# A change to a kernel

A Trainium2 kernel in Tile for eight cores. Each change is traced through the code before it is run; then its result is given, and at the end why.

## The inputs

The reference program's inputs, by name, type and shape, before any split over the cores:

~~~text
L0_attn_x: bfloat16 [8, 512, 128]
L0_ffn_gate_weight: bfloat16 [64, 128]
L0_ffn_e_bias: bfloat16 [64]
L0_ffn_w1: bfloat16 [64, 64, 128]
L0_ffn_w2: bfloat16 [64, 128, 64]
L0_ffn_w3: bfloat16 [64, 64, 128]
L0_ffn_shared_gate: bfloat16 [128, 128]
L0_ffn_shared_up: bfloat16 [128, 128]
L0_ffn_shared_down: bfloat16 [128, 128]
~~~

## The kernel

This version passes the check below.

~~~python
import ml_dtypes
import numpy as np
import concourse.bass as bass
from concourse import mybir
BF = mybir.dt.bfloat16
FP16 = mybir.dt.float16
F32 = mybir.dt.float32
ACT = mybir.ActivationFunctionType
ALU = mybir.AluOpType
AX = mybir.AxisListType
GROUPS = [list(range(8))]
def input_shard_spec():
    a = ("core_a", "core_b", "hbm")
    return {
        "L0_attn_x": (a, None, None),
        "L0_ffn_w1": (a, None, None),
        "L0_ffn_w2": (a, None, None),
        "L0_ffn_w3": (a, None, None),
    }
def kernel(tc, ins, outs):
    nc = tc.nc
    x, gate, ebias = ins["L0_attn_x"], ins["L0_ffn_gate_weight"], ins["L0_ffn_e_bias"]
    w1, w2, w3 = ins["L0_ffn_w1"], ins["L0_ffn_w2"], ins["L0_ffn_w3"]
    sg, su, sd = ins["L0_ffn_shared_gate"], ins["L0_ffn_shared_up"], ins["L0_ffn_shared_down"]
    out = outs[0]
    bf = ml_dtypes.bfloat16
    ident = np.eye(128, dtype=np.float32)
    p = np.arange(128)
    before = (p[:, None] < p[None, :]).astype(np.float32)
    cb_np = np.concatenate([before] * 3 + [before + ident] * 4, axis=1).astype(bf)
    tiny = np.broadcast_to(-(np.arange(64) + 1) * 1e-20, (128, 64)).astype(np.float32)
    hmask = (p[:, None] // 8 == np.arange(16)[None, :]).astype(np.float32)
    ca_np = np.concatenate([ident.astype(bf), hmask.view(bf), hmask.astype(bf)], axis=1)
    cf_np = np.concatenate([tiny, ident], axis=1).astype(np.float32)
    lt_np = -(np.arange(9)[None, :] < np.arange(8)[:, None]).astype(np.float32)
    lt_np[:, 8] = 128.5
    ca_d = nc.inline_tensor(ca_np, name="ca_tab")
    cb_d = nc.inline_tensor(cb_np, name="cb_tab")
    cf_d = nc.inline_tensor(cf_np, name="cf_tab")
    lt_d = nc.inline_tensor(lt_np, name="lt_tab")
    wk_d = [nc.dram_tensor(f"wk_dram{t}", [2, 32, 256], BF) for t in range(2)]
    xh_d = nc.dram_tensor("xh_dram", [16, 512, 8], BF)
    from contextlib import ExitStack
    BANK = 2048
    with ExitStack() as es:
        cp = es.enter_context(tc.sbuf_pool(name="const", bufs=1))
        wp = es.enter_context(tc.sbuf_pool(name="work", bufs=2))
        fb = es.enter_context(tc.sbuf_pool(name="fb", bufs=1))
        pp = es.enter_context(tc.psum_pool(name="pp", bufs=1))
        def ptile(shape, dt, tag, bank, bufs=1):
            return pp.tile(shape, dt, name=tag, tag=tag, offset=bank * BANK, bufs=bufs)
        def rt(shape, dt=F32):
            return ptile(shape, dt, f"rt{flip[0]}", 7 - flip[0])
        flip = [0]
        nmh = cp.tile([128, 1], F32, name="nmh")
        nc.gpsimd.memset(nmh[:], -0.5)
        euler = cp.tile([128, 1], F32, name="euler")
        nc.gpsimd.memset(euler[:], float(np.e))
        zero = cp.tile([128, 512], BF, name="zero")
        nc.vector.memset(zero[:], 0.0)
        def warm(n, width=512):
            pz = ptile([128, 512], F32, "po", 6)
            for _ in range(n):
                nc.tensor.matmul(pz[:, 0:width], zero[:, 0:128], zero[:, 0:width], start=True, stop=True)
        ones = cp.tile([128, 1], BF, name="ones")
        nc.gpsimd.memset(ones[:], 1.0)
        mean_w = cp.tile([128, 1], BF, name="mean_w")
        nc.gpsimd.memset(mean_w[:], 1.0 / 512)
        xm = cp.tile([128, 4, 16, 128], BF, name="xm")
        nc.vector.memset(xm[:, 0, 8:16], 0.0)
        nc.vector.memset(xm[:, 1], 0.0)
        nc.gpsimd.memset(xm[:, 2:4], 0.0)
        warm(5)
        ca = cp.tile([128, 176], BF, name="ca")
        nc.scalar.dma_start(out=ca[:], in_=ca_d[:, :])
        x_sb = cp.tile([128, 4, 128], BF, name="x_sb")
        nc.sync.dma_start(out=x_sb[:], in_=x[0].rearrange("(p k) d -> p k d", k=4))
        cf = cp.tile([128, 192], F32, name="cf")
        nc.sync.dma_start(out=cf[:], in_=cf_d[:, :])
        idb = ca[:, 0:128]
        hmb = ca[:, 160:176]
        hm = ca[:, 128:160].bitcast(F32)
        tiny_t, idf = cf[:, 0:64], cf[:, 64:192]
        graw = cp.tile([64, 128], BF, name="graw")
        nc.sync.dma_start(out=graw[:], in_=gate[:, :])
        w13raw = cp.tile([128, 2, 4, 128], BF, name="w13raw")
        w2raw = cp.tile([128, 8, 64], BF, name="w2raw")
        nc.sync.dma_start(out=w13raw[:, 0], in_=w1.rearrange("e f h -> (e f) h").rearrange("(q p) h -> p q h", p=128))
        nc.sync.dma_start(out=w13raw[:, 1], in_=w3.rearrange("e f h -> (e f) h").rearrange("(q p) h -> p q h", p=128))
        nc.sync.dma_start(out=w2raw[:], in_=w2.rearrange("e h f -> h e f"))
        eb_b = cp.tile([128, 64], BF, name="eb_b")
        nc.sync.dma_start(out=eb_b[:], in_=ebias[:].unsqueeze(0).broadcast_to([128, 64]))
        sraw = cp.tile([128, 3, 128], BF, name="sraw")
        nc.sync.dma_start(out=sraw[:, 0], in_=sg[:, :])
        nc.sync.dma_start(out=sraw[:, 1], in_=su[:, :])
        nc.sync.dma_start(out=sraw[:, 2], in_=sd[:, :])
        cb = cp.tile([128, 896], BF, name="cb")
        nc.sync.dma_start(out=cb[:], in_=cb_d[:, 0:896])
        ust = cb[:, 0:896]
        pid = nc.sync.partition_id()
        lt = cp.tile([64, 9], F32, name="lt")
        nc.sync.dma_start(out=lt[:], in_=lt_d[bass.ds(pid, 1), :].broadcast_to([64, 9]))
        xT = cp.tile([128, 512], BF, name="xT")
        pts2 = [ptile([128, 256], BF, "tt", 4, 2) for _ in range(2)]
        for k in range(4):
            nc.tensor.transpose(pts2[k // 2][:, (k % 2) * 128 : (k % 2 + 1) * 128], x_sb[:, k], idb)
        pmu = rt([128, 1])
        for k in range(4):
            nc.tensor.matmul(pmu[:], x_sb[:, k], mean_w[:], start=(k == 0), stop=(k == 3))
        nc.vector.tensor_copy(xT[:, 0:256], pts2[0][:])
        nc.scalar.copy(xT[:, 256:512], pts2[1][:])
        wbc = cp.tile([128, 2, 32, 256], BF, name="wbc")
        spare = wbc[:].rearrange("p t j c -> p (t j c)").rearrange("p (a b) -> p a b", b=512)
        xsq = spare[:, 31]
        nc.scalar.activation(xsq, xT[:], ACT.Square)
        def mask(eng, s, h):
            eng.tensor_scalar(xm[:, s, h], xT[:, s * 128 : (s + 1) * 128], hm[:, h : h + 1], None, ALU.mult)
        for h in list(range(8, 16)) + list(range(8)):
            s0 = 0 if h >= 8 else 1
            nc.sync.dma_start(
                out=xm[8 * h : 8 * h + 8, s0:4, h],
                in_=xT[8 * h : 8 * h + 8, s0 * 128 : 512].rearrange("p (s t) -> p s t", t=128),
            )
        for h in range(2):
            mask(nc.vector, 0, h)
        warm(2)
        musum = cp.tile([128, 1], F32, name="musum")
        muf = cp.tile([128, 16], F32, name="muf")
        mub = cp.tile([128, 2, 16], BF, name="mub")
        nc.vector.tensor_copy(musum[:], pmu[:])
        nc.vector.tensor_scalar(muf[:], hm, musum[:], None, ALU.mult)
        nc.vector.tensor_copy(mub[:, 0], muf[:])
        nc.vector.tensor_tensor(mub[:, 1], muf[:], mub[:, 0], ALU.subtract)
        mu2 = cp.tile([128, 16], BF, name="mu2")
        nc.gpsimd.tensor_tensor(mu2[:], mub[:, 0], mub[:, 0], ALU.mult)
        for h in range(2, 8):
            mask(nc.vector, 0, h)
        scr = spare[:, 24:30].bitcast(F32).rearrange("p (c a) b -> p c (a b)", a=2)
        sco, prd, slow = scr[:, 0], scr[:, 1], scr[:, 2].rearrange("p (s d) -> p s d", s=4)
        bad = cp.tile([128, 64], BF, name="bad")
        badr = cp.tile([128, 1], BF, name="badr")
        c156 = cp.tile([128, 128], BF, name="c156")
        nc.gpsimd.memset(c156[:], 156.0)
        flag = cp.tile([128, 1], mybir.dt.int32, name="flag")
        nc.gpsimd.memset(slow, 0.0)
        mone = cp.tile([128, 1], F32, name="mone")
        nc.gpsimd.memset(mone[:], -1.0)
        def range_check(pnrm):
            for k in range(4):
                nc.tensor.matmul(pnrm[:, k], xsq[:, k * 128 : (k + 1) * 128], hmb, start=True, stop=False)
                nc.tensor.matmul(pnrm[:, k], c156[:], mu2[:], start=False, stop=True)
            nc.vector.tensor_scalar(bad[:], pnrm[:].rearrange("p k h -> p (k h)"), 75.0, 0.0, ALU.is_gt, ALU.add, accum_out=badr[:])
        def range_flag():
            pf = rt([128, 1])
            nc.tensor.matmul(pf[:], c156[:], badr[:], start=True, stop=True)
            nc.vector.tensor_copy(flag[:], pf[:])
        def slow_attention():
            rv = nc.gpsimd.value_load(flag[0:1, 0:1], min_val=0, max_val=156 * 128 * 64)
            with tc.If(rv > 0):
                g = nc.gpsimd
                kb = spare[:, 0:8].rearrange("p a (b d) -> p (a b) d", d=8)
                kc = spare[:, 8:24].bitcast(F32).rearrange("p (d a) b -> p d (a b)", a=2)
                def tree(v, n, op):
                    while n > 1:
                        n //= 2
                        if op == ALU.add:
                            g.tensor_tensor(v[..., 0:n], v[..., 0:n], v[..., n : 2 * n], ALU.add)
                        else:
                            g.tensor_tensor(v[..., 0:n], v[..., 0:n], v[..., n : 2 * n], ALU.subtract)
                            g.tensor_scalar(v[..., 0:n], v[..., 0:n], 0.0, None, ALU.max)
                            g.tensor_tensor(v[..., 0:n], v[..., 0:n], v[..., n : 2 * n], ALU.add)
                g.dma_start(out=xh_d.rearrange("h (k p) d -> p k h d", p=128)[:, 0], in_=x_sb[:, 0].rearrange("p (h d) -> p h d", d=8))
                for k in range(1, 4):
                    g.dma_start(out=xh_d.rearrange("h (k p) d -> p k h d", p=128)[:, k], in_=x_sb[:, k].rearrange("p (h d) -> p h d", d=8))
                for h in range(16):
                    g.dma_start(out=kb, in_=xh_d[h : h + 1].broadcast_to([128, 512, 8]))
                    km = fb.tile([128, 8], F32, name="km")
                    g.tensor_copy(kc, kb.rearrange("p k d -> p d k"))
                    tree(kc, 512, ALU.add)
                    g.tensor_scalar(km[:], kc[:, :, 0], 1.0 / 512, None, ALU.mult)
                    g.tensor_tensor(kc, kb.rearrange("p k d -> p d k"), km[:].unsqueeze(2).broadcast_to([128, 8, 512]), ALU.subtract)
                    q = fb.tile([128, 8], F32, name="q")
                    o8 = fb.tile([128, 8], F32, name="o8")
                    for s in range(4):
                        g.tensor_tensor(q[:], x_sb[:, s, h * 8 : h * 8 + 8], km[:], ALU.subtract)
                        g.tensor_scalar(sco, kc[:, 0], q[:, 0:1], None, ALU.mult)
                        for d in range(1, 8):
                            g.tensor_scalar(prd, kc[:, d], q[:, d : d + 1], None, ALU.mult)
                            g.tensor_tensor(sco, sco, prd, ALU.add)
                        g.tensor_copy(prd, sco)
                        tree(prd, 512, ALU.max)
                        g.tensor_scalar(sco, sco, prd[:, 0:1], -87.0, ALU.subtract, ALU.max)
                        g.tensor_tensor(sco, euler[:].broadcast_to([128, 512]), sco, ALU.pow)
                        for d in range(8):
                            g.tensor_tensor(prd, sco, kb[:, :, d], ALU.mult)
                            tree(prd, 512, ALU.add)
                            g.tensor_copy(o8[:, d : d + 1], prd[:, 0:1])
                        tree(sco, 512, ALU.add)
                        g.tensor_tensor(sco[:, 0:1], sco[:, 0:1], mone[:], ALU.pow)
                        g.tensor_scalar(slow[:, s, h * 8 : h * 8 + 8], o8[:], sco[:, 0:1], None, ALU.mult)
        V = cp.tile([128, 64, 9], FP16, name="V")
        ck = cp.tile([128, 64], F32, name="ck")
        PE = {mybir.EngineType.PE}
        def prep_values():
            pkey = rt([128, 4, 16])
            for k in range(4):
                for c in range(2):
                    nc.tensor.matmul(pkey[:, k], xT[:, k * 128 : (k + 1) * 128], mub[:, c], start=(c == 0), stop=(c == 1))
            pnrm = ptile([128, 4, 16], F32, "tt", 4, 2)
            nc.scalar.activation(ck[:], pkey[:].rearrange("p k h -> p (k h)"), ACT.Exp, scale=-1.0)
            nc.vector.tensor_copy(V[:, :, 8], ck[:])
            nc.vector.tensor_tensor(
                V[:, :, 0:8],
                x_sb[:].rearrange("p k (h d) -> p (k h) d", d=8),
                ck[:].unsqueeze(2).broadcast_to([128, 64, 8]),
                ALU.mult,
            )
            range_check(pnrm)
        wmine = cp.tile([128, 3, 512], BF, name="wmine")
        wall = cp.tile([128, 8, 3, 512], BF, name="wall")
        sT = cp.tile([128, 3, 128], BF, name="sT")
        gT = cp.tile([128, 64], F32, name="gT")
        ebp = cp.tile([128, 64], F32, name="ebp")
        def prep_weights():
            for m in range(3):
                ptw = rt([128, 512], BF)
                for q in range(4):
                    src = w13raw[:, m, q] if m < 2 else w2raw[:].rearrange("p e f -> p (e f)")[:, q * 128 : (q + 1) * 128]
                    nc.tensor.transpose(ptw[:, q * 128 : (q + 1) * 128], src, idb)
                    if q == 1:
                        yield
                nc.vector.tensor_copy(wmine[:, m], ptw[:])
                yield
            pts = rt([128, 512], BF)
            for m in range(3):
                nc.tensor.transpose(pts[:, m * 128 : (m + 1) * 128], sraw[:, m], idb)
            nc.tensor.transpose(pts[:, 384:448], graw[:], idb[0:64, 0:64])
            yield
            nc.vector.tensor_copy(sT[:], pts[:, 0:384].rearrange("p (a b) -> p a b", a=3))
            nc.vector.tensor_copy(gT[:], pts[:, 384:448])
            nc.vector.tensor_scalar(ebp[:], eb_b[:], 0.5, None, ALU.add)
            yield
            with tc.collective(replica_groups=GROUPS, shared_outs=[wall[:]], sems=1) as cc:
                (recv,) = cc.sems
                cc.remote_dma_broadcast_einops(
                    wall[:].rearrange("p r m f -> p r (m f)"),
                    wmine[:].rearrange("p m f -> p (m f)"),
                    remote_sem=recv,
                    repeat="R p f -> S p R f",
                )
                yield
                cc.wait_inc(recv, 16, acquire=[wall[:]])
            yield
        x1 = cp.tile([128, 4, 128], F32, name="x1")
        x1T = cp.tile([128, 512], BF, name="x1T")
        Msel = cp.tile([128, 4, 64], BF, name="Msel")
        wTs = cp.tile([64, 512], F32, name="wTs")
        estash = cp.tile([128, 6, 16, 128], BF, name="estash")
        stash_ix = {(1, 0): 0, (2, 0): 1, (3, 0): 2, (2, 1): 3, (3, 1): 4, (3, 2): 5}
        def ln_stats(src):
            st = wp.tile([128, 6], F32, name="st")
            nc.vector.bn_stats(st[:], src)
            return ln_rest(st)
        def ln_rest(st):
            mv = wp.tile([128, 2], F32, name="mv", bufs=3)
            nc.vector.bn_aggr(mv[:], st[:])
            ve = wp.tile([128, 1], F32, name="ve")
            rs = wp.tile([128, 1], F32, name="rs", bufs=3)
            nc.gpsimd.tensor_scalar(ve[:], mv[:, 1:2], 1.0, 1e-5, ALU.mult, ALU.add)
            nc.gpsimd.tensor_tensor(rs[:], ve[:], nmh[:], ALU.pow)
            return mv, rs
        def layernorm(dst, src):
            mv, rs = ln_stats(src)
            nc.vector.tensor_scalar(dst, src, mv[:, 0:1], rs[:], ALU.subtract, ALU.mult)
        units = [(s_, h0, nh) for s_, nh in ((0, 2), (1, 2), (2, 4), (3, 8)) for h0 in range(0, 16, nh)]
        def scores(s, h0, nh):
            nk = 4 - s
            w = nh * 128
            ps = ptile([128, 1024], F32, "S", 0, 2)
            for jj in range(nk):
                for c in range(0, w, 512):
                    c1 = min(w, c + 512)
                    nc.tensor.matmul(
                        ps[:, jj * w + c : jj * w + c1],
                        xT[:, (s + jj) * 128 : (s + jj + 1) * 128],
                        xm[:, s, h0 : h0 + nh].rearrange("p h t -> p (h t)")[:, c:c1],
                        start=True,
                        stop=True,
                    )
            es_t = wp.tile([128, 1024], BF, name="es_t", bufs=5)
            nc.scalar.activation(es_t[:, 0 : nk * w], ps[:, 0 : nk * w], ACT.Exp)
            return es_t
        def keep_transposed(s, h0, nh, es_t):
            nk = 4 - s
            if nk == 1:
                return
            ptt = ptile([128, nk - 1, nh, 128], BF, "tt", 4, 2)
            for jj in range(1, nk):
                for i in range(nh):
                    nc.tensor.transpose(ptt[:, jj - 1, i], es_t[:, (jj * nh + i) * 128 : (jj * nh + i + 1) * 128], idb)
            i0 = stash_ix[(s + 1, s)]
            nc.vector.tensor_copy(estash[:, i0 : i0 + nk - 1, h0 : h0 + nh], ptt[:])
        def pv(s, h0, nh, es_t, po, i0=0, i1=None):
            for i in range(i0, i1 or nh):
                h = h0 + i
                for j in range(4):
                    lhs = (
                        es_t[:, ((j - s) * nh + i) * 128 : ((j - s) * nh + i + 1) * 128]
                        if j >= s
                        else estash[:, stash_ix[(s, j)], h]
                    )
                    nc.tensor.matmul(po[:, h], lhs, V[:, j * 16 + h], start=(j == 0), stop=(j == 3))
        def route(s, po):
            rc = wp.tile([128, 16], F32, name="rc")
            nc.vector.reciprocal(rc[:], po[:, :, 8])
            yield None
            att = wp.tile([128, 128], F32, name="att")
            nc.vector.tensor_tensor(
                att[:].rearrange("p (h d) -> p h d", d=8),
                po[:, :, 0:8],
                rc[:].unsqueeze(2).broadcast_to([128, 16, 8]),
                ALU.mult,
            )
            yield None
            nc.vector.copy_predicated(att[:], flag[:].broadcast_to([128, 128]), slow[:, s])
            yield 0
            ys = wp.tile([128, 128], F32, name="ys", bufs=3)
            nc.vector.tensor_tensor(ys[:], att[:], x_sb[:, s], ALU.add)
            yield None
            st = wp.tile([128, 6], F32, name="st")
            nc.vector.bn_stats(st[:], ys[:])
            yield None
            mv, rs = ln_rest(st)
            yield 1
            nc.vector.tensor_scalar(x1[:, s], ys[:], mv[:, 0:1], rs[:], ALU.subtract, ALU.mult)
            yield 2
            p1 = ptile([128, 128], F32, "gu2", 2) if s == 1 else rt([128, 128])
            nc.tensor.transpose(p1[:], x1[:, s], idf)
            yield 3
            x1Tf = wp.tile([128, 128], F32, name="x1Tf")
            nc.scalar.copy(x1Tf[:], p1[:])
            if s < 2:
                nc.scalar.copy(x1T[:, s * 128 : (s + 1) * 128], p1[:])
            yield 4
            pl = ptile([128, 64], F32, "gu3", 3) if s == 1 else rt([128, 64])
            nc.tensor.matmul(pl[:], x1Tf[:], gT[:], start=True, stop=True)
            th = wp.tile([128, 64], F32, name="th", bufs=4)
            nc.scalar.activation(th[:], pl[:], ACT.Tanh, scale=0.5)
            yield 5
            sc = wp.tile([128, 64], F32, name="sc", bufs=4)
            nc.gpsimd.tensor_scalar(sc[:], th[:], 0.5, 0.5, ALU.mult, ALU.add)
            sfc = wp.tile([128, 64], F32, name="sfc", bufs=3)
            nc.vector.scalar_tensor_tensor(sfc[:], th[:], 0.5, ebp[:], ALU.mult, ALU.add)
            yield None
            m8 = wp.tile([128, 8, 8], F32, name="m8")
            for gidx in range(8):
                nc.vector.max(m8[:, gidx], sfc[:, gidx * 8 : (gidx + 1) * 8])
                yield None
            gs = wp.tile([128, 8], F32, name="gs")
            nc.vector.tensor_tensor(gs[:], m8[:, :, 0], m8[:, :, 1], ALU.add)
            yield None
            gm = wp.tile([128, 8], F32, name="gm")
            nc.vector.max(gm[:], gs[:])
            yield 6
            tmp = wp.tile([128, 64], F32, name="tmp", bufs=4)
            nc.vector.scalar_tensor_tensor(
                tmp[:].rearrange("p (a b) -> p a b", b=8),
                gs[:].unsqueeze(2).broadcast_to([128, 8, 8]),
                gm[:, 3:4],
                sfc[:].rearrange("p (a b) -> p a b", b=8),
                ALU.is_ge,
                ALU.mult,
            )
            yield None
            nc.vector.tensor_tensor(tmp[:], tmp[:], tiny_t, ALU.add)
            yield None
            t8 = wp.tile([128, 8], F32, name="t8", bufs=4)
            nc.vector.max(t8[:], tmp[:])
            yield None
            nc.vector.tensor_scalar(Msel[:, s], tmp[:], t8[:, 7:8], None, ALU.is_ge)
            yield 7
            wu = wp.tile([128, 64], F32, name="wu", bufs=4)
            den = wp.tile([128, 1], F32, name="den", bufs=4)
            nc.vector.scalar_tensor_tensor(wu[:], tmp[:], t8[:, 7:8], sc[:], ALU.is_ge, ALU.mult, accum_out=den[:])
            yield None
            nc.vector.tensor_scalar(den[:], den[:], 1e-20, 0.4, ALU.add, ALU.mult)
            yield None
            nc.vector.reciprocal(den[:], den[:])
            yield None
            (nc.gpsimd if s == 0 else nc.vector).tensor_scalar(wu[:], wu[:], den[:], None, ALU.mult)
            yield 8
            pw = rt([64, 128])
            nc.tensor.transpose(pw[:], wu[:], idf)
            if s >= 2:
                nc.gpsimd.tensor_copy(x1T[:, s * 128 : (s + 1) * 128], x1Tf[:])
            yield 9
            nc.scalar.copy(wTs[:, s * 128 : (s + 1) * 128], pw[:])
            yield 10
        def run(b, stage):
            flip[0] = 1 if b == 3 else 0 if b == 2 else flip[0]
            while done[b] < stage:
                got = next(R[b])
                if got is not None:
                    done[b] = got
        def seq(order):
            for b in map(int, order.replace(" ", "")):
                flip[0] = 1 if b == 3 and done[3] < 7 else 0
                got = next(R[b])
                if got is not None:
                    done[b] = got
        done = {}
        prs = cp.tile([128, 17, 2, 512], BF, name="prs")
        def wtile(j, m):
            return sT[:, m] if j == 32 else wall[:, j // 4, m, (j % 4) * 128 : (j % 4 + 1) * 128]
        ffn_units = [(q, t) for t in range(2) for q in range(17)]
        gu = {}
        def ffn_mm(k, fill=0):
            q, t = ffn_units[k]
            tok = slice(256 * t, 256 * t + 256)
            n = 2 if q < 16 else 1
            pair = []
            for m in range(2):
                bank = 4 + k % 2 if m == 0 else k % 4 if k < 26 else (k - 26) % 3
                pm = ptile([128, 2, 256], F32, f"gu{bank}", bank)
                for _ in range(fill * m):
                    nc.tensor.matmul(pm[:].rearrange("p a b -> p (a b)"), zero[:, 0:128], zero[:], start=True, stop=True)
                for i in range(n):
                    nc.tensor.matmul(pm[:, i], wtile(2 * q + i, m), x1T[:, tok], start=True, stop=True)
                pair.append(pm)
            gu[k] = pair
        halves = {}
        def ffn_silu(k):
            n = 2 if ffn_units[k][0] < 16 else 1
            sl = wp.tile([128, 2, 256], BF, name="sl", bufs=8)
            nc.scalar.activation(sl[:, 0:n], gu[k][0][:, 0:n], ACT.Silu)
            halves[k] = sl
        def ffn_up(k, kind):
            n = 2 if ffn_units[k][0] < 16 else 1
            pu = gu.pop(k)[1]
            if kind != "D":
                ub = wp.tile([128, 2, 256], BF, name="ub", bufs=6)
                nc.scalar.copy(ub[:, 0:n], pu[:, 0:n])
                pu = ub
            halves[k] = halves[k], pu, kind
        def ffn_act(k, kind):
            ffn_silu(k)
            ffn_up(k, kind)
        def ffn_mul(k):
            q, t = ffn_units[k]
            n = 2 if q < 16 else 1
            sl, pu, kind = halves.pop(k)
            (nc.gpsimd if kind == "P" else nc.vector).tensor_tensor(
                prs[:, q, 0:n, 256 * t : 256 * t + 256], pu[:, 0:n], sl[:, 0:n], ALU.mult
            )
        call = cp.tile([64, 9, 1], F32, name="call")
        nc.gpsimd.memset(call[:, 8], 1.0)
        warm_act = cp.tile([128, 1], F32, name="warm_act")
        pws = prep_weights()
        R = {}
        plan = {
            8: [(0, 0)], 9: [(0, 1)], 10: [(0, 2)], 11: [(0, 4)], 12: [(0, 5)], 13: [(0, 6)], 14: [(0, 7)], 15: [(0, 8)],
            16: [(1, 0)], 17: [(1, 1)], 18: [(1, 2), (0, 10)],
        }
        mixed = {mybir.EngineType.PE, mybir.EngineType.Activation, mybir.EngineType.DVE, mybir.EngineType.Pool}
        with tc.manual_schedule(engines=mixed):
            ets = {0: scores(*units[0])}
            ets[1] = scores(*units[1])
            prep_values()
            po = {}
            for n in range(21):
                if n == 5:
                    slow_attention()
                if n + 2 < len(units):
                    ets[n + 2] = scores(*units[n + 2])
                if n < len(units):
                    keep_transposed(*units[n], ets[n])
                if n > 0:
                    u = units[n - 1]
                    if u[1] == 0:
                        flip[0] = u[0] % 2
                        po[u[0]] = ptile([128, 16, 9], F32, f"po{flip[0]}", 6 + flip[0])
                    pv(*u, ets.pop(n - 1), po[u[0]])
                    if n == 1:
                        range_flag()
                    for _ in range({2: 1, 3: 1, 4: 1, 5: 1, 6: 1, 7: 1, 8: 2, 9: 1, 20: 1}.get(n, 0)):
                        next(pws)
                    if units[n][0] != u[0]:
                        R[u[0]], done[u[0]] = route(u[0], po[u[0]]), -1
                for b, stage in plan.get(n, []):
                    run(b, stage)
            def mm(*ks):
                for k in ks:
                    ffn_mm(k)
            flip[0] = 1
            po[3] = ptile([128, 16, 9], F32, "po1", 7)
            R[3], done[3] = route(3, po[3]), -1
            A, M = ffn_act, ffn_mul
            def keep_warm(n, bank):
                pz = ptile([128, 512], F32, f"gu{bank}", bank)
                nc.tensor.matmul(pz[:, 0:n], zero[:, 0:128], zero[:, 0:n], start=True, stop=True)
            pv(*units[20], ets[20], po[3], 0, 3)
            keep_warm(384, 0)
            seq("1")
            pv(*units[20], ets.pop(20), po[3], 3)
            keep_warm(320, 0)
            seq("11")
            nc.scalar.activation(warm_act[:], nmh[:], ACT.Silu)
            pv(*units[21], ets.pop(21), po[3])
            seq("2222 1 2121 3131313")
            mm(0, 1)
            keep_warm(512, 2)
            A(0, "P")
            seq("2")
            seq("2")
            seq("2")
            mm(2)
            ffn_silu(1)
            seq("2")
            ffn_up(1, "P")
            seq("313 11111 3 1 2")
            mm(3)
            seq("3")
            seq("3")
            ffn_silu(2)
            seq("3")
            ffn_mm(4, 1)
            ffn_up(2, "P")
            M(0)
            M(1)
            A(3, "P")
            mm(5)
            M(2)
            A(4, "P")
            seq("21212222 22 22 3 2323323323 33")
            pc = ptile([64, 512], F32, "po", 6)
            def cumsum(s):
                nc.tensor.matmul(pc[:], Msel[:, s], ust[:, 384 - 128 * s : 896 - 128 * s], start=(s == 0), stop=(s == 3))
            cumsum(0)
            cumsum(1)
            mm(6)
            M(3)
            A(5, "P")
            A(6, "D")
            seq("31313131 33")
            pn = ptile([64, 1], F32, "rt0", 7)
            for s in range(4):
                nc.tensor.matmul(pn[:], Msel[:, s], ones[:], start=(s == 0), stop=(s == 3))
            mm(7)
            cmine = cp.tile([64, 1], F32, name="cmine")
            nc.vector.tensor_copy(cmine[:], pn[:])
            with tc.collective(replica_groups=GROUPS, shared_outs=[call[:, 0:8]], sems=1) as cc:
                (recv,) = cc.sems
                cc.remote_dma_broadcast_einops(call[:, 0:8], cmine[:], remote_sem=recv, repeat="R p f -> S p R f")
                M(4)
                mm(8)
                A(7, "D")
                M(5)
                M(6)
                seq("23232323")
                cumsum(2)
                seq("1")
                A(8, "P")
                mm(9)
                seq("1")
                M(7)
                A(9, "D")
                cumsum(3)
                seq("2")
                M(8)
                mm(10)
                seq("2")
                M(9)
                A(10, "P")
                seq("3")
                mm(11)
                seq("3")
                M(10)
                A(11, "D")
                mm(12)
                cc.wait_inc(recv, 16, acquire=[call[:, 0:8]])
            cl = cp.tile([64, 9], F32, name="cl")
            thr = cp.tile([64, 1], F32, name="thr")
            nc.vector.scalar_tensor_tensor(
                cl[:], call[:].rearrange("p r f -> p (r f)"), 1.0, lt[:], ALU.mult, ALU.mult, accum_out=thr[:]
            )
            wk = cp.tile([64, 512], BF, name="wk")
            for t in range(2):
                tok = slice(256 * t, 256 * t + 256)
                nc.vector.scalar_tensor_tensor(wk[:, tok], pc[:, tok], thr[:], wTs[:, tok], ALU.is_le, ALU.mult)
                nc.sync.dma_start(out=wk_d[t].rearrange("h j c -> j h c"), in_=wk[:, tok])
            M(11)
            for t in range(2):
                for q0, q1 in ((0, 2), (2, 5), (5, 8), (8, 12), (12, 16)):
                    nc.sync.dma_start(
                        out=wbc[:, t, 2 * q0 : 2 * q1],
                        in_=wk_d[t][:, 2 * q0 : 2 * q1].unsqueeze(1).broadcast_to([2, 64, 2 * (q1 - q0), 256]),
                    )
            fin = cp.tile([128, 4, 128], BF, name="fin")
            every = cp.tile([128, 2, 8, 2, 128], BF, name="every")
            def weigh(q, t, pool):
                tok = slice(256 * t, 256 * t + 256)
                (nc.gpsimd if pool else nc.vector).tensor_tensor(
                    prs[:, q, :, tok], prs[:, q, :, tok], wbc[:, t, 2 * q : 2 * q + 2], ALU.mult
                )
            def open_acc(blocks, bank):
                acc = ptile([128, len(blocks), 128], F32, f"pacc{bank}", bank)
                for n, b in enumerate(blocks):
                    nc.tensor.matmul(acc[:, n], idf, x1[:, b], start=(n == 0), stop=False, skip_group_check=True)
                return acc
            def ffn_out(q, t, blocks, acc, last=False):
                for i in range(2 if q < 16 else 1):
                    for n, s in enumerate(blocks):
                        lhs = prs[:, q, i, 256 * t + s * 128 : 256 * t + (s + 1) * 128]
                        nc.tensor.matmul(acc[:, n], lhs, wtile(2 * q + i, 2), start=False, stop=last, skip_group_check=True)
            def finish(acc, blocks):
                k = len(blocks)
                mv2 = wp.tile([128, 2, 2], F32, name="mv2")
                st2 = wp.tile([128, 2, 6], F32, name="st2")
                for i in range(k):
                    nc.vector.bn_stats(st2[:, i], acc[:, i])
                for i in range(k):
                    nc.vector.bn_aggr(mv2[:, i], st2[:, i])
                rs2 = wp.tile([128, 2], F32, name="rs2")
                if k == 1:
                    nc.scalar.activation(rs2[:, 0:1], mv2[:, 0, 1:2], ACT.Sqrt, bias=eps[:])
                else:
                    nc.gpsimd.tensor_scalar(rs2[:], mv2[:, :, 1], 1.0, 1e-5, ALU.mult, ALU.add)
                    nc.gpsimd.tensor_tensor(rs2[:], rs2[:], nmh[:].broadcast_to([128, 2]), ALU.pow)
                return acc, blocks, mv2, rs2
            def normalise(part):
                acc, blocks, mv2, rs2 = part
                if len(blocks) == 1:
                    nc.vector.reciprocal(rs2[:, 0:1], rs2[:, 0:1])
                for i, b in enumerate(blocks):
                    nc.vector.tensor_scalar(fin[:, b], acc[:, i], mv2[:, i, 0:1], rs2[:, i : i + 1], ALU.subtract, ALU.mult)
            def send(cc, b0, n, sem):
                cc.remote_dma_broadcast_einops(
                    every[:, b0 // 2, :, b0 % 2 : b0 % 2 + n].rearrange("p r b d -> p r (b d)"),
                    fin[:, b0 : b0 + n].rearrange("p b d -> p (b d)"),
                    remote_sem=sem,
                    repeat="R p f -> S p R f",
                )
            def store(t, eng):
                eng.dma_start(
                    out=out.rearrange("r (p k) d -> p r k d", k=4)[:, :, 2 * t : 2 * t + 2], in_=every[:, t]
                )
            eps = cp.tile([128, 1], F32, name="eps")
            nc.gpsimd.memset(eps[:], 1e-5)
            jobs = [(q, t) for t in range(2) for q in range(16)]
            accs = {}
            made = [0]
            due, ready3 = [], []
            clock = {True: 0.0, False: 0.0}
            left = {0: 16, 2: 16}
            def job(pool):
                if made[0] < 32:
                    q, t = jobs[made[0]]
                    weigh(q, t, pool)
                    clock[pool] = max(clock[pool], clock[False] - 0.4, 0.39 * made[0] + 0.6) + (1.11 if pool else 0.34)
                    made[0] += 1
                    due.append((clock[pool], q, t))
            def outs(upto, most=99, upto3=None):
                due.sort()
                while due and due[0][0] <= upto and most > 0:
                    most -= 1
                    at, q, t = due.pop(0)
                    if t == 0:
                        if 0 not in accs:
                            accs[0] = open_acc((0, 1), 7)
                            ffn_out(16, 0, (0, 1), accs[0])
                        left[0] -= 1
                        ffn_out(q, 0, (0, 1), accs[0], left[0] == 0)
                    else:
                        if 2 not in accs:
                            accs[2] = open_acc((2,), 6)
                            accs[3] = open_acc((3,), 3)
                        left[2] -= 1
                        ffn_out(q, 1, (0,), accs[2])
                        ready3.append((at, q))
                while ready3 and ready3[0][0] <= (upto if upto3 is None else upto3):
                    ffn_out(ready3.pop(0)[1], 1, (1,), accs[3])
            start = 20
            part = None
            wait = 0
            kinds = "DDPDDDDD" + "DCDCCDCCDCCDCC"
            with ExitStack() as late:
                def advance():
                    nonlocal part, wait, cc
                    if part is not None and wait == 0:
                        normalise(part)
                        cc = late.enter_context(tc.collective(replica_groups=GROUPS, shared_outs=[every[:, 0]], sems=1))
                        send(cc, 0, 2, cc.sems[0])
                        part, wait = None, -1
                    if wait > 0:
                        wait -= 1
                    if part is None and wait == 0 and left[0] == 0:
                        part, wait = finish(accs[0], (0, 1)), 2
                for k in range(12, 34):
                    u = k - start
                    if k + 1 < 34:
                        mm(k + 1)
                    A(k, kinds[k - 12])
                    M(k)
                    if u >= 0:
                        clock[False] += 0.34 if kinds[k - 12] == "C" else 0.6
                        if u % 3 != 2 or u > 7:
                            job(True)
                        job(False)
                        if u % 3 == 2:
                            job(False)
                        outs(clock[False] - 0.7, 1 if u < 6 else 2)
                    advance()
                nc.scalar.activation(warm_act[:], eps[:], ACT.Sqrt)
                ffn_started = False
                while made[0] < 32:
                    if made[0] % 4 == 0 and made[0] < 27:
                        job(True)
                    job(False)
                    outs(clock[False] - 0.7)
                    advance()
                    if 2 in accs and not ffn_started:
                        ffn_started = True
                        ffn_out(16, 1, (0,), accs[2])
                        ffn_out(16, 1, (1,), accs[3])
                while wait >= 0:
                    outs(1e9, 2, clock[False] - 1)
                    advance()
                outs(1e9, 99, clock[False] - 1)
                outs(1e9)
                cc.wait_inc(cc.sems[0], 16, acquire=[every[:, 0]])
            with tc.collective(replica_groups=GROUPS, shared_outs=[every[:, 1]], sems=1) as cc:
                p2 = finish(accs[2], (2,))
                p3 = finish(accs[3], (3,))
                normalise(p2)
                send(cc, 2, 1, cc.sems[0])
                normalise(p3)
                send(cc, 3, 1, cc.sems[0])
                nc.scalar.copy(warm_act[:], fin[:, 3, 0:1])
                store(0, nc.scalar)
                cc.wait_inc(cc.sems[0], 32, acquire=[every[:, 1]])
            store(1, nc.sync)
~~~

## The check

Each version is built for the chip and then run in the instruction-level simulator with its race detector on. The run must end, and the outputs must be finite and agree with the reference within bounds. A version can fail by a data race, a semaphore race, a deadlock, NaN or inf, wrong values, a read of memory that it has not written, or a refusal by the build. The simulator fills memory that was never written with NaN and refuses most reads of bytes that still belong to an earlier tile. Tile gives a tile its slot at its first write; tiles of one tag take their slots in the order in which the code first writes them, while other ready work may be reordered; a deadlock over slots is found when the kernel is built. The race detector takes semaphore waits and drains, with what follows from them, as order. Queue order serves between TensorE's matmuls and transposes, except in the row-tile case below; on another engine it does not order a compute instruction's write after an earlier compute instruction's read, whatever the distance. It also counts as data races, when nothing orders them, two engines on one PSUM bank and 32-partition quadrant, reads included; two matmuls from different row tiles of one tiling mode into one bank and quadrant; and two Pool instructions in which different Q7 cores both read or both write the same 16 partitions, the cores being counted from each operand's start partition. A wait on an engine's compute instruction covers its earlier compute instructions. Most reads of SBUF or PSUM bytes last written under another tensor's name are refused, padding included.

## Change 1, to the kernel above

~~~diff
--- before.py
+++ after.py
@@ -334,15 +334,19 @@
             yield 1
             nc.vector.tensor_scalar(x1[:, s], ys[:], mv[:, 0:1], rs[:], ALU.subtract, ALU.mult)
             yield 2
-            p1 = ptile([128, 128], F32, "gu2", 2) if s == 1 else rt([128, 128])
+            p1 = ptile([128, 128], F32, "tt", 4, 2) if s == 1 else rt([128, 128])
             nc.tensor.transpose(p1[:], x1[:, s], idf)
             yield 3
             x1Tf = wp.tile([128, 128], F32, name="x1Tf")
-            nc.scalar.copy(x1Tf[:], p1[:])
-            if s < 2:
-                nc.scalar.copy(x1T[:, s * 128 : (s + 1) * 128], p1[:])
+            if s == 1:
+                nc.vector.tensor_copy(x1T[:, 128:256], p1[:])
+                nc.vector.tensor_copy(x1Tf[:], p1[:])
+            else:
+                nc.scalar.copy(x1Tf[:], p1[:])
+            if s == 0:
+                nc.scalar.copy(x1T[:, 0:128], p1[:])
             yield 4
-            pl = ptile([128, 64], F32, "gu3", 3) if s == 1 else rt([128, 64])
+            pl = ptile([128, 64], F32, "tt", 4, 2) if s == 1 else rt([128, 64])
             nc.tensor.matmul(pl[:], x1Tf[:], gT[:], start=True, stop=True)
             th = wp.tile([128, 64], F32, name="th", bufs=4)
             nc.scalar.activation(th[:], pl[:], ACT.Tanh, scale=0.5)
@@ -396,15 +400,9 @@
             yield 9
             nc.scalar.copy(wTs[:, s * 128 : (s + 1) * 128], pw[:])
             yield 10
-        def run(b, stage):
-            flip[0] = 1 if b == 3 else 0 if b == 2 else flip[0]
-            while done[b] < stage:
-                got = next(R[b])
-                if got is not None:
-                    done[b] = got
         def seq(order):
             for b in map(int, order.replace(" ", "")):
-                flip[0] = 1 if b == 3 and done[3] < 7 else 0
+                flip[0] = 1 if b in (0, 3) and done[b] < 7 else 0
                 got = next(R[b])
                 if got is not None:
                     done[b] = got
@@ -431,14 +429,14 @@
         halves = {}
         def ffn_silu(k):
             n = 2 if ffn_units[k][0] < 16 else 1
-            sl = wp.tile([128, 2, 256], BF, name="sl", bufs=8)
+            sl = wp.tile([128, 2, 256], BF, name="sl", bufs=10)
             nc.scalar.activation(sl[:, 0:n], gu[k][0][:, 0:n], ACT.Silu)
             halves[k] = sl
         def ffn_up(k, kind):
             n = 2 if ffn_units[k][0] < 16 else 1
             pu = gu.pop(k)[1]
             if kind != "D":
-                ub = wp.tile([128, 2, 256], BF, name="ub", bufs=6)
+                ub = wp.tile([128, 2, 256], BF, name="ub", bufs=8)
                 nc.scalar.copy(ub[:, 0:n], pu[:, 0:n])
                 pu = ub
             halves[k] = halves[k], pu, kind
@@ -458,8 +456,8 @@
         pws = prep_weights()
         R = {}
         plan = {
-            8: [(0, 0)], 9: [(0, 1)], 10: [(0, 2)], 11: [(0, 4)], 12: [(0, 5)], 13: [(0, 6)], 14: [(0, 7)], 15: [(0, 8)],
-            16: [(1, 0)], 17: [(1, 1)], 18: [(1, 2), (0, 10)],
+            8: "000", 9: "000", 11: "0", 12: "00", 13: "0", 14: "00000", 15: "00000", 16: "101010", 17: "10101",
+            18: "10000", 19: "1100",
         }
         mixed = {mybir.EngineType.PE, mybir.EngineType.Activation, mybir.EngineType.DVE, mybir.EngineType.Pool}
         with tc.manual_schedule(engines=mixed):
@@ -486,8 +484,7 @@
                         next(pws)
                     if units[n][0] != u[0]:
                         R[u[0]], done[u[0]] = route(u[0], po[u[0]]), -1
-                for b, stage in plan.get(n, []):
-                    run(b, stage)
+                seq(plan.get(n, ""))
             def mm(*ks):
                 for k in ks:
                     ffn_mm(k)
@@ -495,88 +492,84 @@
             po[3] = ptile([128, 16, 9], F32, "po1", 7)
             R[3], done[3] = route(3, po[3]), -1
             A, M = ffn_act, ffn_mul
-            def keep_warm(n, bank):
-                pz = ptile([128, 512], F32, f"gu{bank}", bank)
-                nc.tensor.matmul(pz[:, 0:n], zero[:, 0:128], zero[:, 0:n], start=True, stop=True)
-            pv(*units[20], ets[20], po[3], 0, 3)
-            keep_warm(384, 0)
+            nc.scalar.activation(warm_act[:], nmh[:], ACT.Silu)
+            pv(*units[20], ets.pop(20), po[3])
             seq("1")
-            pv(*units[20], ets.pop(20), po[3], 3)
-            keep_warm(320, 0)
-            seq("11")
-            nc.scalar.activation(warm_act[:], nmh[:], ACT.Silu)
+            mm(0)
             pv(*units[21], ets.pop(21), po[3])
             seq("2222 1 2121 3131313")
-            mm(0, 1)
-            keep_warm(512, 2)
+            mm(1)
             A(0, "P")
+            M(0)
+            mm(2)
+            A(1, "P")
             seq("2")
+            mm(3)
             seq("2")
+            ffn_silu(2)
             seq("2")
-            mm(2)
-            ffn_silu(1)
+            ffn_up(2, "P")
             seq("2")
-            ffn_up(1, "P")
             seq("313 11111 3 1 2")
-            mm(3)
+            M(1)
+            mm(4)
+            ffn_silu(3)
             seq("3")
             seq("3")
-            ffn_silu(2)
+            ffn_up(3, "P")
             seq("3")
-            ffn_mm(4, 1)
-            ffn_up(2, "P")
-            M(0)
-            M(1)
-            A(3, "P")
             mm(5)
             M(2)
             A(4, "P")
+            mm(6)
+            M(3)
+            A(5, "P")
             seq("21212222 22 22 3 2323323323 33")
             pc = ptile([64, 512], F32, "po", 6)
             def cumsum(s):
                 nc.tensor.matmul(pc[:], Msel[:, s], ust[:, 384 - 128 * s : 896 - 128 * s], start=(s == 0), stop=(s == 3))
             cumsum(0)
             cumsum(1)
-            mm(6)
-            M(3)
-            A(5, "P")
-            A(6, "D")
+            mm(7)
+            A(6, "C")
+            mm(8)
+            cumsum(2)
+            A(7, "C")
+            M(4)
+            mm(9)
             seq("31313131 33")
             pn = ptile([64, 1], F32, "rt0", 7)
             for s in range(4):
                 nc.tensor.matmul(pn[:], Msel[:, s], ones[:], start=(s == 0), stop=(s == 3))
-            mm(7)
             cmine = cp.tile([64, 1], F32, name="cmine")
             nc.vector.tensor_copy(cmine[:], pn[:])
             with tc.collective(replica_groups=GROUPS, shared_outs=[call[:, 0:8]], sems=1) as cc:
                 (recv,) = cc.sems
                 cc.remote_dma_broadcast_einops(call[:, 0:8], cmine[:], remote_sem=recv, repeat="R p f -> S p R f")
-                M(4)
-                mm(8)
-                A(7, "D")
                 M(5)
+                A(8, "C")
                 M(6)
+                mm(10)
+                M(7)
+                seq("1")
+                A(9, "P")
+                seq("1")
                 seq("23232323")
-                cumsum(2)
-                seq("1")
-                A(8, "P")
-                mm(9)
-                seq("1")
-                M(7)
-                A(9, "D")
                 cumsum(3)
-                seq("2")
                 M(8)
-                mm(10)
+                mm(11)
+                A(10, "D")
                 seq("2")
                 M(9)
-                A(10, "P")
+                mm(12)
+                seq("2")
+                A(11, "D")
+                M(10)
                 seq("3")
-                mm(11)
+                mm(13)
                 seq("3")
-                M(10)
-                A(11, "D")
-                mm(12)
+                A(12, "D")
+                M(11)
                 cc.wait_inc(recv, 16, acquire=[call[:, 0:8]])
             cl = cp.tile([64, 9], F32, name="cl")
             thr = cp.tile([64, 1], F32, name="thr")
@@ -588,7 +581,7 @@
                 tok = slice(256 * t, 256 * t + 256)
                 nc.vector.scalar_tensor_tensor(wk[:, tok], pc[:, tok], thr[:], wTs[:, tok], ALU.is_le, ALU.mult)
                 nc.sync.dma_start(out=wk_d[t].rearrange("h j c -> j h c"), in_=wk[:, tok])
-            M(11)
+            M(12)
             for t in range(2):
                 for q0, q1 in ((0, 2), (2, 5), (5, 8), (8, 12), (12, 16)):
                     nc.sync.dma_start(
@@ -682,7 +675,7 @@
             start = 20
             part = None
             wait = 0
-            kinds = "DDPDDDDD" + "DCDCCDCCDCCDCC"
+            kinds = "DPDDDDD" + "DCDCCDCCDCCDCC"
             with ExitStack() as late:
                 def advance():
                     nonlocal part, wait, cc
@@ -695,14 +688,14 @@
                         wait -= 1
                     if part is None and wait == 0 and left[0] == 0:
                         part, wait = finish(accs[0], (0, 1)), 2
-                for k in range(12, 34):
+                for k in range(13, 34):
                     u = k - start
                     if k + 1 < 34:
                         mm(k + 1)
-                    A(k, kinds[k - 12])
+                    A(k, kinds[k - 13])
                     M(k)
                     if u >= 0:
-                        clock[False] += 0.34 if kinds[k - 12] == "C" else 0.6
+                        clock[False] += 0.34 if kinds[k - 13] == "C" else 0.6
                         if u % 3 != 2 or u > 7:
                             job(True)
                         job(False)
~~~

### Trace

1. The hunks, in order.
 - `route`: for s == 1, `p1` and `pl` move from tags gu2/gu3 (banks 2, 3) to tag "tt" (bank 4, 2 bufs). The two copies out of `p1` move from ScalarE to VectorE.
 - `run` is removed; `seq` takes flip 1 for b in (0, 3) while done < 7 (tag rt1, bank 6), else rt0 (bank 7).
 - `sl` goes from 8 to 10 bufs, `ub` from 6 to 8.
 - `plan` becomes strings of single steps for n = 8..19.
 - After the loop: `keep_warm` and the split pv(20) are gone; mm, A, M and cumsum(2) are re-ordered; mm(13) and A(12) come before the wait, M(12) after it.
 - `kinds` loses one D, and the last ffn loop starts at 13.

2. The yields of `route` decide every `seq`. Counted: reciprocal 1, att 2, predicated copy 3 (done 0), ys 4, bn_stats 5, ln_rest 6, x1 7, p1 8, copies 9, pl/th 10, sfc 11, eight maxima 12-19, gs 20, gm 21, tmp 22-23, t8 24, Msel 25 (done 7), wu 26, den 27-28, wu scale 29, pw 30, wTs 31.
 Block 0 under the new plan: n=8 to 3, n=9 to 6, n=11 to 7, n=12 to 9, n=13 to 10, n=14 to 15, n=15 to 20, n=16 to 23, n=17 to 25, n=18 to 29, n=19 to 31. The generator ends exactly used up.
 Block 1: n=16 to 3, n=17 to 6, n=18 to 7, n=19 to 9. R[0] is made at n=8 (`units[8][0]` is 1) and R[1] at n=16, both before `seq(plan.get(n, ""))`. No StopIteration or missing key arises.

3. Does the changed flip collide with a live po tile? At n=12 and 13 block 0 has done < 7, so p1 and pl use rt1, bank 6. po0 of block 0 was last read at step 2, in n=8, so bank 6 is free; po1 of block 1 is on bank 7 from n=9. po[2] first writes bank 6 at n=17, after block 0's `th` has read pl in n=13. At n=19 pw of block 0 has done = 7, hence rt0, bank 7; po1 of block 1 was last read at its step 2, in n=16. po[3] takes bank 7 after the loop, behind `nc.scalar.copy(wTs...)` of n=19. Every earlier holder ends earlier in code.

4. `next(pws)` also uses flip. The last rt of `prep_weights` is pts, reached by the seventh next, in n=8; that call stands above `seq("000")`, when flip is still 0. At n=9 flip is set to 1 by `flip[0] = u[0] % 2` in any case, and that next only sends. So weights stay on bank 7.

5. Slots of "tt": pts2 two tiles, pnrm one, `keep_transposed` for units 0..19 twenty, then p1 (step 8, n=19) and pl (after the loop). The unit 19 call is in n=19 ahead of the plan; units 20 and 21 return at `if nk == 1`. p1 waits for the estash copy of unit 18, pl for that of unit 19, both earlier on VectorE. p1 is 512 B and pl 256 B, inside a bank. Two VectorE copies read p1, and VectorE may read PSUM as fp32; the outputs are SBUF.
 gu4 and gu5 share banks 4 and 5. mm(0) writes gu4 after `seq("1")`, which contains pl and its Tanh; mm(1) writes gu5 later still. The holders are finished in code before each, so no cycle.

6. Is x1T ready for mm(0)? Its operand is columns 0:256. Columns 0:128 come from block 0 step 9 (n=12, `if s == 0`), columns 128:256 from VectorE at block 1 step 9 (n=19). `wall` is acquired by the tenth `next(pws)` at n=20. All precede mm(0), and Tile makes the semaphores between engines.
 gu0 lies in S slot 0: unit 20's Exp was issued at n=18. gu2 and gu3 follow unit 21's Exp at n=19.

7. Steps after the loop. Block 1 is at 10 after `seq("1")`, the state that the old path reached with "1" and "11". The first long string takes block 2 to 6, block 1 to 16 and block 3 to 4. po[3] was read in block 3 steps 1-2, so the rt0 p1 of block 2 can take bank 7. Block 3's p1 uses rt1, bank 6, after block 2's po0 reads. Its pl is read by Tanh before `cumsum(0)` opens pc on bank 6.
 "2121..." leaves blocks 1 and 2 at 25 and block 3 at 19. cumsum(2) is now early; does Msel[:, 2] exist? Step 25 of block 2 writes it in that string, so yes. "31313131 33" brings block 3 to 25, before pn reads all four Msel. cumsum(3) follows. pc's bank has no other matmul between start and stop.

8. gu banks by k, each needing the earlier user to be finished: mm(2) gu4/gu2, after A(0); mm(3) gu5/gu3, after A(1); mm(4) gu4/gu0, after silu(2) and A(0); mm(5) gu5/gu1, after silu(3) and A(1); mm(6) gu4/gu2, after A(4) and up(2); mm(7) gu5/gu3, after A(5) and up(3); mm(8) gu4/gu0, after A(6) and A(4); mm(9) gu5/gu1, after A(7) and A(5); mm(10) gu4/gu2, after A(8) and A(6); mm(11) gu5/gu3, after A(9) and A(7); mm(12) gu4/gu0, after A(10) and A(8); mm(13) gu5/gu1, after A(11) and A(9). In the loop mm(14) needs A(12) on gu4 and M(10) on gu2, both earlier. mm(15) on gu3 needs M(11), also earlier.

9. Does every unit get silu, up and multiply once? A or silu/up covers 0..12, M covers 0..12 with M(12) after the wk loop, and the loop takes 13..33. `kinds` has 7 + 14 = 21 letters for 21 trips, and `kinds[k - 13]` gives 13 D, 14 P as before. Kind "C" makes `ub` in SBUF and multiplies on VectorE; "P" also has `ub`, so GpSimd touches no PSUM, which the Trainium skill's PSUM page forbids it.

10. rt0 late: pn is released by the cmine copy before block 1's pw (first `seq("1")`); its wTs copy is the next "1". Block 2's pw and copy come before block 3's. All four end at 31, so wTs is full before wk. x1T columns 256:512 are written by GpSimd at step 30 of blocks 2 and 3, before mm(17).

11. Space: const pool about 166,080 B, work about 38,720 B with the new bufs, fb 96 B: 204,896 B. The Trainium skill's SBUF page gives about 208 KiB usable, so about 8 KiB remain.

12. Removed `keep_warm` matmuls wrote zeros that nobody read; removed `run` has no other caller; `fill` defaults to 0.

13. The riskiest access is mm(0) on bank 4 just after the new tt tile pl. It closes with `nc.scalar.activation(th[:], pl[:], ...)`, issued in the `seq("1")` above it, and Tile's release. No fault was found; the forecast is a pass, with residual doubt about tags that share an offset.

Verdict before the run: it passes the check (chance of passing: 88 in 100).

### Result

The version passed the check.

## Why change 1 passed

A near version deadlocked:

~~~text
concourse.bass_interp.DeadlockException: Deadlock detected!
Tile rt0_10140 (needed by I-10141, InstMatmult from kernel.py::338) is waiting for a slot of tag 'rt0' (without tag= or offset=, a tile's tag is its name) of pool 'pp' (bufs=1); live tiles on the bytes of that tag's free slots: po1_10056.
If tiles on the same bytes must be live at the same time, give one of them other bytes, for example with offset= or a larger ring window.
Core 0, ins I-10143, InstTensorCopy from kernel.py::345 deadlocked waiting for instruction I-10141, InstMatmult from kernel.py::338 to complete in instruction I-10143
[cut]
~~~

From that version to this one:

~~~diff
--- before.py
+++ after.py
@@ -403,5 +403,5 @@
         def seq(order):
             for b in map(int, order.replace(" ", "")):
-                flip[0] = 1 if b == 3 and done[3] < 7 else 0
+                flip[0] = 1 if b in (0, 3) and done[b] < 7 else 0
                 got = next(R[b])
                 if got is not None:
~~~

The tightest place is block 0's `p1`, written at n=12 by `nc.tensor.transpose(p1[:], x1[:, s], idf)`. Block 1's accumulator `po1` has held bank 7 since n=9, and its last reader, `att`, is block 1's second step, at n=16.

The line that keeps them apart is `flip[0] = 1 if b in (0, 3) and done[b] < 7 else 0`. Block 0 then takes `rt1` on bank 6. The bank is free there: `po0` was last read at n=8, and block 2's `po0` opens at n=17.

The near version tests `b == 3`, so block 0 took `rt0`, on bank 7. Its message names that pair: `rt0_10140` waits, and `po1_10056` is live on those bytes. The stuck `InstTensorCopy` is likely the `else` copy into `x1Tf`. The cycle likely closes because, under `tc.manual_schedule(engines=mixed)`, the transpose stands ahead of block 1's remaining `pv` matmuls, which must finish before `po1` is freed.

The original kernel was safe because `run` kept `flip[0]` for block 0, and `flip[0] = u[0] % 2` had set it to 1 at n=9.

The rule, from the message: a tile gets its slot only once no live tile holds those bytes. The near version gave no program, so nothing reaches a chip.

The trace in hindsight. Step 3 decided it: it put block 0's `p1` and `pl` on bank 6 and found `po1` on bank 7 from n=9, the pair that the near version's message names.

One detail there is false: "At n=19 pw of block 0 has done = 7". Block 0 passes step 29, which yields 8, at n=18, so done is 8; the result is still `rt0`. Step 5 also has a false detail: `for n in range(21)` ends at n=20, so `keep_transposed` is never called for unit 21, and only unit 20 returns at `if nk == 1`; the count of twenty tiles stands.

Step 13 called `mm(0)` on bank 4 the riskiest access. Its closing line holds, but the narrower escape was step 3's. The simulator pass settles the doubt about tags that share an offset for this build. The space total in step 11 is approximate and recounts to about the same size.

To carry over. When a change moves which code sets a flag that chooses a PSUM bank, follow the flag for each block at each tile's first write, and check that the accumulator live on the chosen bank has had its last reader in the code before that write.
